# A change to a kernel

A Trainium2 kernel in raw Bass. Each change is traced through the code before it is run; then its result is given, and at the end why.

## The inputs

The reference program's inputs, by name, type and shape:

~~~text
x: float32 [50000, 160]
src: int32 [50000]
dst: int32 [50000]
edge_attr_32: float32 [50000, 32]
node_vec1: float32 [50000, 1]
L0_gnn_W1: float32 [64, 8, 64]
L0_gnn_W2: float32 [32, 8, 64]
L0_gnn_W3: float32 [64, 8, 32]
L0_gnn_W4: float32 [32, 8, 32]
L0_gnn_Wm: float32 [160, 160]
L0_gnn_bm: float32 [160]
L0_gnn_Wu: float32 [320, 160]
L0_gnn_bu: float32 [160]
~~~

## The kernel

This version passes the check below.

~~~python
from contextlib import ExitStack
import concourse.bass as bass
from concourse import mybir
F32 = mybir.dt.float32
BF16 = mybir.dt.bfloat16
I32 = mybir.dt.int32
U32 = mybir.dt.uint32
ALU = mybir.AluOpType
ACT = mybir.ActivationFunctionType
P = 128
TILES = 4
M2 = 8
GE = P * TILES
D = 160
NS, NV, DE = 64, 32, 32
NQ = 12
NPROD = 22
USES = 7
EPS = 1e-5
def shift(group, by, m=2):
    j, u = group
    return j + (u + by) // m, (u + by) % m
def number(group, m=2):
    return group[0] * m + group[1]
def at_least(group, least, m=2):
    return not isinstance(group[0], int) or number(group, m) >= least
def run_slots(engine, slot, first, last, loop_from, loop_to, m=2):
    assert loop_from % m == 0 and loop_to % m == 0
    for s in range(first, loop_from):
        slot((s // m, s % m))
    with engine.Fori(loop_from // m, loop_to // m) as j:
        for u in range(m):
            slot((j, u))
    for s in range(loop_to, last):
        slot((s // m, s % m))
def build(nc, x, x_t, dst_idx, src_idx, src_row, edge_attr, w1, w2, w3, w4, wm_t, wu, bu, ident, select,
          sum_select, lower, trash, out):
    n_nodes = x.shape[0]
    n_groups = dst_idx.shape[0]
    n_rows = (n_nodes + 2 * P - 1) // P * P
    full = n_nodes // GE
    rest = (n_nodes - full * GE) // TILES
    n_out = full + (rest > 0)
    assert rest * TILES + full * GE == n_nodes
    agg = nc.dram_tensor("agg", [n_rows, D], F32, kind="Internal").ap()
    with ExitStack() as ctx:
        def sb(name, shape, dt=F32):
            return ctx.enter_context(nc.sbuf_tensor(name, shape, dt))
        def two(name, shape, dt=F32):
            return [sb(f"{name}{u}", shape, dt) for u in range(2)]
        def sem(name):
            return ctx.enter_context(nc.semaphore(name))
        ident_sb = sb("ident_sb", [P, P])
        ident_bf = sb("ident_bf", [P, P], BF16)
        select_sb = sb("select_sb", [3 * DE, NQ * P], BF16)
        sum_sb = sb("sum_sb", [P, NV])
        lower_sb = sb("lower_sb", [P, P])
        trash_sb = sb("trash_sb", [P, TILES])
        ones_bf = sb("ones_bf", [P, 1], BF16)
        w1_sb = sb("w1_sb", [P, 4, NS])
        w2_sb = sb("w2_sb", [P, 2, NS])
        w3_sb = sb("w3_sb", [P, P])
        w4_sb = sb("w4_sb", [P, 2, NV])
        wc_s = sb("wc_s", [P, D])
        wc_v = sb("wc_v", [97, D])
        wux_sb = sb("wux_sb", [D // 2 + 1, 2, D])
        zeros = sb("zeros", [P, 14 * D])
        dst_sb = two("dst_sb", [P, TILES], I32)
        src_sb = two("src_sb", [P, TILES], I32)
        row_sb = two("row_sb", [P, TILES, P], I32)
        e_sb = two("e_sb", [P, TILES, DE])
        e_low = sb("e_low", [P, TILES, DE])
        e3 = two("e3", [P, TILES, 3, DE], BF16)
        xg = two("xg", [P, TILES, D])
        spread = sb("spread", [P, TILES, 4, P])
        eT = two("eT", [3 * DE, GE], BF16)
        XY = two("XY", [P, 6, GE])
        prod = two("prod", [P, NPROD, GE])
        S_sb = two("S_sb", [P, GE])
        V_sb = two("V_sb", [97, GE])
        same = two("same", [P, TILES, P])
        same_low = two("same_low", [P, TILES, P], BF16)
        msg = two("msg", [P, TILES, D])
        summed = two("summed", [P, 2, 2 * D + 2])
        to_trash = sb("to_trash", [P, TILES])
        moved = sb("moved", [P, TILES])
        row_idx = two("row_idx", [P, TILES], I32)
        stage = prod[0][:, :, :].rearrange("p n e -> p (n e)")
        wm_a, wm_b = stage[:, 0:225], stage[0:32, 225:450]
        wu2_a, wu2_b = stage[:, 450:610], stage[0:32, 610:770]
        select_st = stage[0:3 * DE, 1024:1024 + NQ * P]
        nodes = prod[0][:, :, :].rearrange("p n e -> p (n e)")
        nodes2 = prod[1][:, :, :].rearrange("p n e -> p (n e)")
        an = [nodes[:, b * 640:(b + 1) * 640] for b in range(4)]
        yn = [nodes[:, (4 + b) * 640:(5 + b) * 640] for b in range(4)]
        on = [nodes[:, (8 + b) * 640:(9 + b) * 640] for b in range(4)]
        xT = [nodes2[0:D // 2 + 1, b * 2 * GE:(b + 1) * 2 * GE].rearrange("k (h e) -> k h e", h=2)
              for b in range(M2)]
        stats = two("stats", [P, TILES, 6])
        mv = two("mv", [P, TILES, 2])
        eps_sb = sb("eps_sb", [P, 1])
        std = two("std", [P, TILES])
        rstd = two("rstd", [P, TILES])
        shift_n = two("shift_n", [P, TILES])
        ps = ctx.enter_context(nc.psum_tensor("ps", [P, 8, 512], F32))
        M_BANK, S_BANK, V_BANK, T_BANK, E_BANK = 0, 2, 3, 4, 6
        msg_ps = ps[:, M_BANK:M_BANK + 2, 0:2 * D]
        sum_ps = ps[:, M_BANK:M_BANK + 2, 0:2 * D + 2]
        consts_in = sem("consts_in")
        table_zero = [sem(f"table_zero{u}") for u in range(2)]
        dst_e_in = [sem(f"dst_e_in{u}") for u in range(2)]
        src_in = [sem(f"src_in{u}") for u in range(2)]
        x_gathered = [sem(f"x_gathered{u}") for u in range(2)]
        scattered = sem("scattered")
        xT_in = [sem(f"xT_in{b}") for b in range(M2)]
        agg_in = [sem(f"agg_in{b}") for b in range(M2)]
        nodes_out = [sem(f"nodes_out{b}") for b in range(M2)]
        e_rests = sem("e_rests")
        parts_added_pool = sem("parts_added_pool")
        same_low_done = sem("same_low_done")
        pool_passed = sem("pool_passed")
        wc_ready = sem("wc_ready")
        t_ready = sem("t_ready")
        e_ready = sem("e_ready")
        S_ready = sem("S_ready")
        V_ready = sem("V_ready")
        msg_ready = sem("msg_ready")
        summed_ready = sem("summed_ready")
        upd_ready = sem("upd_ready")
        x_spread = sem("x_spread")
        e_rounded = sem("e_rounded")
        scaled = sem("scaled")
        t_free = sem("t_free")
        S_copied = sem("S_copied")
        V_copied = sem("V_copied")
        msg_copied = sem("msg_copied")
        summed_copied = sem("summed_copied")
        std_done = sem("std_done")
        normed = sem("normed")
        setup_done = sem("setup_done")
        wc_copied = sem("wc_copied")
        multiplied = sem("multiplied")
        parts_added_dve = sem("parts_added_dve")
        same_done = sem("same_done")
        idx_step = sem("idx_step")
        ones_set = sem("ones_set")
        ln_step = sem("ln_step")
        dve_passed = sem("dve_passed")
        rstd_step = sem("rstd_step")
        LN = 9
        AHEAD = M2 - 1
        ZEROINGS = n_rows // P // 14
        DVE_SETUP = 10
        def hold(engine, passed):
            engine.sem_inc(passed, 1)
        block = ctx.enter_context(nc.Block())
        @block.sync
        def _(sp):
            for to, frm in (
                (select_st, select), (wm_a, wm_t[0:P, :]), (wm_b, wm_t[P:D, :]),
                (wu2_a, wu[D:D + P, :]), (wu2_b, wu[D + P:2 * D, :]),
                (ident_sb[:, :], ident), (sum_sb[:, :], sum_select), (lower_sb[:, :], lower),
                (trash_sb[:, :], trash), (wux_sb[0:D // 2, 0, :], wu[0:D // 2, :]),
                (wux_sb[0:D // 2, 1, :], wu[D // 2:D, :]), (wux_sb[D // 2:D // 2 + 1, 1, :], bu), (w3_sb[:, :], w3), (w4_sb[:, :, :], w4),
            ):
                sp.dma_start(to, frm).then_inc(consts_in, 16)
            sp.dma_start(w1_sb[:, :, :], w1).then_inc(consts_in, 16)
            sp.dma_start(w2_sb[:, :, :], w2).then_inc(consts_in, 16)
            def load_dst_e(g):
                if at_least(g, 2):
                    sp.wait_ge(x_gathered[g[1]], g[0] * 64)
                    sp.wait_ge(e_rests, number(g) * 2 - 2)
                sp.dma_start(dst_sb[g[1]][:, :], dst_idx[number(g), :, :]).then_inc(dst_e_in[g[1]], 16)
                sp.dma_start(e_sb[g[1]][:, :, :], edge_attr[number(g), :, :, :]).then_inc(dst_e_in[g[1]], 16)
            def zero_table(k):
                if k >= 2:
                    sp.wait_ge(table_zero[k % 2], 16 * (k // 2))
                sp.dma_start(agg.rearrange("(p k r) d -> p k (r d)", p=P, r=14)[:, k, :],
                             zeros[:, :]).then_inc(table_zero[k % 2], 16)
            def load_src(g):
                if at_least(g, 2):
                    sp.wait_ge(idx_step, number(g) * 3 - 3)
                sp.dma_start(src_sb[g[1]][:, :], src_idx[number(g), :, :]).then_inc(src_in[g[1]], 16)
                sp.dma_start(row_sb[g[1]][:, :, :],
                             src_row[number(g), :, :].to_broadcast([P, GE])
                             .rearrange("p (s e) -> p s e", s=TILES)).then_inc(src_in[g[1]], 16)
            def slot(s):
                if not isinstance(s[0], int) or 0 <= number(s) + 3 < n_groups:
                    load_dst_e(shift(s, 3))
                if not isinstance(s[0], int) or 0 <= number(s) < n_groups:
                    load_src(s)
                if isinstance(s[0], int) and number(s) < 3:
                    for k in range(ZEROINGS * (number(s) + 3) // 6, ZEROINGS * (number(s) + 4) // 6):
                        zero_table(k)
            sp.wait_ge(setup_done, 1)
            run_slots(sp, slot, -3, n_groups, 4, (n_groups - 3) // 2 * 2)
            def load_xT(c):
                if at_least(c, M2, M2):
                    sp.wait_ge(upd_ready, number(c, M2) - M2 + 1)
                sp.dma_start(xT[c[1]][0:D // 2, :, :], x_t[number(c, M2), :, :, :]).then_inc(xT_in[c[1]], 16)
            def load_agg(c):
                if at_least(c, 4, M2):
                    sp.wait_ge(ln_step, number(c, M2) * LN - 4 * LN + 1)
                parts = rest if isinstance(c[0], int) and number(c, M2) == full else P
                sp.dma_start(an[c[1] % 4][0:parts, :],
                             agg[bass.ds(number(c, M2) * GE, parts * TILES), :].rearrange("(p s) d -> p (s d)", s=TILES)
                             ).then_inc(agg_in[c[1]], 16)
            sp.wait_ge(ones_set, M2)
            for b in range(AHEAD):
                load_xT((0, b))
            sp.wait_ge(scattered, 16 * TILES * n_groups)
            def node_slot(c):
                load_agg(c)
                if not isinstance(c[0], int) or number(c, M2) + AHEAD < n_out:
                    load_xT(shift(c, AHEAD, M2))
            run_slots(sp, node_slot, 0, n_out, M2, (full - AHEAD) // M2 * M2, M2)
        @block.gpsimd
        def _(pool):
            def gather(g, q):
                if q == 0:
                    pool.wait_ge(dst_e_in[g[1]], g[0] * 32 + 32)
                    if at_least(g, 2):
                        pool.wait_ge(x_spread, number(g) * 4 - 4)
                hold(pool, pool_passed)
                nc.gpsimd.indirect_dma_start(
                    xg[g[1]][:, q, :], None, x,
                    bass.IndirectOffsetOnAxis(dst_sb[g[1]][:, q:q + 1].bitcast(U32), 0)
                ).then_inc(x_gathered[g[1]], 16)
            def e_rest(g, step):
                pool.wait_ge(e_rounded, number(g) * 2 + step + 1)
                high, mid, low = (e3[g[1]][:, :, k, :] for k in range(3))
                if step == 0:
                    if at_least(g, 1):
                        pool.wait_ge(e_rests, number(g) * 2)
                    nc.gpsimd.tensor_tensor(e_low[:, :, :], e_sb[g[1]][:, :, :], high, ALU.subtract).then_inc(e_rests, 1)
                else:
                    pool.wait_ge(e_rests, number(g) * 2 + 1)
                    nc.gpsimd.tensor_tensor(low, e_low[:, :, :], mid, ALU.subtract).then_inc(e_rests, 1)
            def add_parts(g, step):
                if step == 0:
                    pool.wait_ge(multiplied, number(g) * NQ + NQ + 2)
                else:
                    pool.wait_ge(parts_added_pool, number(g) * 2 + 1)
                total = prod[g[1]][:, 16, :]
                nc.gpsimd.tensor_tensor(total, total, prod[g[1]][:, 18 + 2 * step, :],
                                        ALU.add).then_inc(parts_added_pool, 1)
            def mask_same(g):
                pool.wait_ge(same_done, number(g) + 1)
                if at_least(g, 2):
                    pool.wait_ge(summed_ready, number(g) - 1)
                nc.gpsimd.tensor_tensor(same_low[g[1]][:, :, :], same[g[1]][:, :, :],
                                        lower_sb[:, :].unsqueeze(1).to_broadcast([P, TILES, P]),
                                        ALU.mult).then_inc(same_low_done, 1)
            def scatter(g, q):
                if q == 0:
                    pool.wait_ge(summed_copied, number(g) + 1)
                    pool.wait_ge(idx_step, number(g) * 3 + 3)
                if at_least(g, 1) or q:
                    pool.wait_ge(scattered, number(g) * 64 + q * 16)
                else:
                    for u in range(2):
                        pool.wait_ge(table_zero[u], 16 * ((ZEROINGS - u + 1) // 2))
                hold(pool, pool_passed)
                nc.gpsimd.indirect_dma_start(
                    agg, bass.IndirectOffsetOnAxis(row_idx[g[1]][:, q:q + 1].bitcast(U32), 0),
                    summed[g[1]][:, q // 2, q % 2 * D:(q % 2 + 1) * D], None, compute_op=ALU.add).then_inc(scattered, 16)
            pool.wait_ge(consts_in, 16 * 16)
            def slot(s):
                live = lambda d: not isinstance(s[0], int) or 0 <= number(s) + d < n_groups
                for q in range(TILES):
                    if live(-3):
                        scatter(shift(s, -3), q)
                    if live(2):
                        gather(shift(s, 2), q)
                    if q < 2 and live(-1):
                        add_parts(shift(s, -1), q)
                    if q == 2 and live(-1):
                        mask_same(shift(s, -1))
                    if q % 2 == 1 and live(2):
                        e_rest(shift(s, 2), q // 2)
            run_slots(pool, slot, -2, n_groups + 3, 4, (n_groups - 2) // 2 * 2)
            def node_slot(c):
                n = number(c, M2)
                parts = rest if isinstance(n, int) and n == full else P
                pool.wait_ge(normed, n + 1)
                hold(pool, pool_passed)
                pool.dma_start(out[bass.ds(n * GE, parts * TILES), :].rearrange("(p s) d -> p (s d)", s=TILES),
                               on[c[1] % 4][0:parts, :]).then_inc(nodes_out[c[1]], 16)
            run_slots(pool, node_slot, 0, n_out, M2, full // M2 * M2, M2)
            for b in range(M2):
                pool.wait_ge(nodes_out[b], 16 * ((n_out - b + M2 - 1) // M2))
        @block.scalar
        def _(act):
            act.wait_ge(consts_in, 16 * 16)
            half = 0.5 ** 0.5
            nc.scalar.mul(w1_sb[:, :, :], w1_sb[:, :, :], half / (64 * 8) ** 0.5).then_inc(scaled, 1)
            nc.scalar.mul(w2_sb[:, :, :], w2_sb[:, :, :], half / (3 * 32 * 8) ** 0.5).then_inc(scaled, 1)
            nc.scalar.mul(w3_sb[:, :], w3_sb[:, :], half / (64 * 8) ** 0.5).then_inc(scaled, 1)
            nc.scalar.mul(w4_sb[:, :, :], w4_sb[:, :, :], half / (32 * 8) ** 0.5).then_inc(scaled, 1)
            act.sem_inc(t_free, 2)
            def spread_x(g, k):
                if k == 0:
                    act.wait_ge(x_gathered[g[1]], g[0] * 64 + 64)
                    if at_least(g, 1):
                        act.wait_ge(t_ready, number(g) * USES - USES + 5)
                    frm = xg[g[1]][:, :, 0:NS].unsqueeze(2).to_broadcast([P, TILES, 2, NS])
                    to = spread[:, :, 0, :].rearrange("p q (r a) -> p q r a", r=2)
                else:
                    frm = xg[g[1]][:, :, NS + k - 1:D:3].unsqueeze(2).to_broadcast([P, TILES, 4, NV])
                    to = spread[:, :, k, :].rearrange("p q (r a) -> p q r a", r=4)
                nc.scalar.activation(to, frm, ACT.Copy).then_inc(x_spread, 1)
            def evacuate(g, k):
                if k == 0 and at_least(g, 2):
                    act.wait_ge(multiplied, number(g) * NQ - NQ + 2)
                act.wait_ge(t_ready, number(g) * USES + k + 1)
                bank = ps[:, T_BANK + (g[1] * USES + k) % 2, :]
                if k == 0:
                    to, frm = eT[g[1]][:, :], bank.bitcast(BF16)[0:3 * DE, 0:GE]
                else:
                    to, frm = XY[g[1]][:, k - 1, :], bank
                nc.scalar.activation(to, frm, ACT.Copy).then_inc(t_free, 1)
            def round_e(g, step):
                if step == 0:
                    act.wait_ge(dst_e_in[g[1]], g[0] * 32 + 32)
                    if at_least(g, 2):
                        act.wait_ge(t_ready, number(g) * USES - 2 * USES + 1)
                else:
                    act.wait_ge(e_rests, number(g) * 2 + 1)
                nc.scalar.activation(e3[g[1]][:, :, step, :], (e_low if step else e_sb[g[1]])[:, :, :],
                                     ACT.Copy).then_inc(e_rounded, 1)
            def copy_S(g):
                act.wait_ge(S_ready, number(g) + 1)
                if at_least(g, 2):
                    act.wait_ge(msg_ready, number(g) - 1)
                nc.scalar.activation(S_sb[g[1]][:, :], ps[:, S_BANK, :], ACT.Copy).then_inc(S_copied, 1)
            def copy_V(g):
                act.wait_ge(V_ready, number(g) + 1)
                if at_least(g, 2):
                    act.wait_ge(msg_ready, number(g) - 1)
                nc.scalar.activation(V_sb[g[1]][0:96, :], ps[0:96, V_BANK, :], ACT.Copy).then_inc(V_copied, 1)
            def copy_msg(g):
                act.wait_ge(msg_ready, number(g) + 1)
                if at_least(g, 2):
                    act.wait_ge(summed_ready, number(g) - 1)
                nc.scalar.activation(msg[g[1]][:, :, :].rearrange("p (a b) d -> p a (b d)", a=2), msg_ps,
                                     ACT.Copy).then_inc(msg_copied, 1)
            def copy_summed(g):
                act.wait_ge(summed_ready, number(g) + 1)
                if at_least(g, 2):
                    act.wait_ge(scattered, number(g) * 64 - 64)
                nc.scalar.activation(summed[g[1]][:, :, :], sum_ps, ACT.Copy).then_inc(summed_copied, 1)
            def slot(s):
                live = lambda d: not isinstance(s[0], int) or 0 <= number(s) + d < n_groups
                if live(0):
                    evacuate(s, 5)
                    evacuate(s, 6)
                if live(2):
                    round_e(shift(s, 2), 0)
                if live(1):
                    evacuate(shift(s, 1), 0)
                    for k in range(2):
                        spread_x(shift(s, 1), k)
                if live(-2):
                    copy_msg(shift(s, -2))
                if live(1):
                    for k in range(2, 4):
                        spread_x(shift(s, 1), k)
                if live(-2):
                    copy_summed(shift(s, -2))
                if live(2):
                    round_e(shift(s, 2), 1)
                if live(-1):
                    copy_V(shift(s, -1))
                if live(1):
                    evacuate(shift(s, 1), 1)
                if live(-1):
                    copy_S(shift(s, -1))
                if live(1):
                    for k in range(2, 5):
                        evacuate(shift(s, 1), k)
            run_slots(act, slot, -2, n_groups + 2, 4, (n_groups - 2) // 2 * 2)
            def node_slot(c):
                n, v = number(c, M2), c[1] % 2
                if at_least(c, 1, M2):
                    d = shift(c, -1, M2)
                    m, b = number(d, M2), d[1] % 4
                    parts = rest if isinstance(m, int) and m == full else P
                    act.wait_ge(rstd_step, m * 2 + 2)
                    if at_least(d, 4, M2):
                        stored = shift(d, -4, M2)
                        act.wait_ge(nodes_out[stored[1]], stored[0] * 16 + 16)
                    for q in range(TILES):
                        last = nc.scalar.activation(on[b][0:parts, q * D:(q + 1) * D], yn[b][0:parts, q * D:(q + 1) * D],
                                                    ACT.Identity, bias=shift_n[b % 2][0:parts, q:q + 1],
                                                    scale=rstd[b % 2][0:parts, q:q + 1])
                    last.then_inc(normed, 1)
                if not isinstance(n, int) or n < n_out:
                    parts = rest if isinstance(n, int) and n == full else P
                    act.wait_ge(ln_step, n * LN + LN)
                    if at_least(c, 2, M2):
                        act.wait_ge(rstd_step, n * 2 - 2)
                    nc.scalar.activation(std[v][0:parts], mv[v][0:parts, :, 1], ACT.Sqrt,
                                         bias=eps_sb[0:parts, :]).then_inc(std_done, 1)
            run_slots(act, node_slot, 0, n_out + 1, M2, full // M2 * M2, M2)
        @block.vector
        def _(dve):
            nc.vector.memset(zeros[:, :], 0.0).then_inc(setup_done, 1)
            nc.vector.memset(ones_bf[:, :], 1.0).then_inc(setup_done, 1)
            nc.vector.memset(eps_sb[:, :], EPS).then_inc(setup_done, 1)
            for u in range(2):
                nc.vector.memset(V_sb[u][96:97, :], 1.0).then_inc(setup_done, 1)
            dve.wait_ge(consts_in, 16 * 16)
            nc.vector.tensor_copy(ident_bf[:, :], ident_sb[:, :]).then_inc(setup_done, 1)
            nc.vector.tensor_copy(select_sb[:, :], select_st).then_inc(setup_done, 1)
            for h in range(2):
                half = wux_sb[0:D // 2, h, D // 2 * h:D // 2 * (h + 1)]
                nc.vector.scalar_tensor_tensor(half, ident_sb[0:D // 2, 0:D // 2], 2.0, half,
                                               ALU.mult, ALU.add).then_inc(setup_done, 1)
            dve.wait_ge(wc_ready, 1)
            nc.vector.tensor_copy(wc_s[:, :], ps[:, M_BANK, 0:D]).then_inc(wc_copied, 1)
            nc.vector.tensor_copy(wc_v[:, :], ps[0:97, M_BANK + 1, 0:D]).then_inc(wc_copied, 1)
            dve.wait_ge(setup_done, DVE_SETUP - 1)
            nc.vector.memset(to_trash[:, :], 0.0).then_inc(setup_done, 1)
            dve.sem_inc(multiplied, 2)
            def multiply(g, q):
                if q == 0:
                    if at_least(g, 2):
                        dve.wait_ge(S_ready, number(g) - 1)
                        dve.wait_ge(V_ready, number(g) - 1)
                    dve.wait_ge(t_free, number(g) * USES + 4)
                if q == 4:
                    dve.wait_ge(t_free, number(g) * USES + 7)
                if q == 6:
                    dve.wait_ge(t_free, number(g) * USES + 9)
                dve.wait_ge(e_ready, number(g) * NQ + q + 1)
                tiles = XY[g[1]]
                if q < 4:
                    count, first, frm = 1, q, tiles[:, 0:1, :]
                elif q < 6:
                    count, first, frm = 3, 4 + 3 * (q - 4), tiles[:, 1:4, :]
                else:
                    fours, i = divmod(q - 6, 3)
                    step = 4 + fours - (1 + i)
                    count, first, frm = 2, 10 + 2 * (q - 6), tiles[:, 1 + i:4 + fours + 1:step, :]
                edge = ps[:, E_BANK + q % 2, :].unsqueeze(1).to_broadcast([P, count, GE])
                nc.vector.tensor_tensor(prod[g[1]][:, first:first + count, :], frm, edge,
                                        ALU.mult).then_inc(multiplied, 1)
            def add_parts(g, step):
                if step == 0:
                    dve.wait_ge(multiplied, number(g) * NQ + 9 + 2)
                else:
                    dve.wait_ge(parts_added_dve, number(g) * 2 + 1)
                total = prod[g[1]][:, 10, :]
                nc.vector.tensor_tensor(total, total, prod[g[1]][:, 12 + 2 * step, :],
                                        ALU.add).then_inc(parts_added_dve, 1)
            def find_same(g):
                dve.wait_ge(src_in[g[1]], g[0] * 32 + 32)
                if at_least(g, 2):
                    dve.wait_ge(summed_ready, number(g) - 1)
                nc.vector.tensor_tensor(same[g[1]][:, :, :], row_sb[g[1]][:, :, :],
                                        src_sb[g[1]][:, :].unsqueeze(2).to_broadcast([P, TILES, P]),
                                        ALU.is_equal).then_inc(same_done, 1)
            def rows(g, step):
                n = number(g)
                if step == 1:
                    dve.wait_ge(idx_step, n * 3 + 1)
                    dve.wait_ge(summed_copied, n + 1)
                    nc.vector.scalar_tensor_tensor(moved[:, :].rearrange("p (a b) -> p a b", a=2),
                                                   summed[g[1]][:, :, 2 * D:2 * D + 2], 1.0,
                                                   to_trash[:, :].rearrange("p (a b) -> p a b", a=2),
                                                   ALU.min, ALU.mult).then_inc(idx_step, 1)
                    return
                if step == 2:
                    dve.wait_ge(idx_step, n * 3 + 2)
                    if at_least(g, 2):
                        dve.wait_ge(scattered, n * 64 - 64)
                    nc.vector.tensor_tensor(row_idx[g[1]][:, :], moved[:, :], src_sb[g[1]][:, :],
                                            ALU.add).then_inc(idx_step, 1)
                    return
                if at_least(g, 1):
                    dve.wait_ge(idx_step, n * 3)
                dve.wait_ge(src_in[g[1]], g[0] * 32 + 32)
                nc.vector.tensor_tensor(to_trash[:, :], trash_sb[:, :], src_sb[g[1]][:, :],
                                        ALU.subtract).then_inc(idx_step, 1)
            dve.wait_ge(setup_done, DVE_SETUP)
            def slot(s):
                live = lambda d: not isinstance(s[0], int) or 0 <= number(s) + d < n_groups
                for q in range(NQ):
                    if q in (1, 5) and live(-1):
                        add_parts(shift(s, -1), q // 5)
                    if q == 3 and live(-1):
                        find_same(shift(s, -1))
                    if q in (3, 8, 11) and live(-2):
                        rows(shift(s, -2), (3, 8, 11).index(q))
                    if live(0):
                        multiply(s, q)
            run_slots(dve, slot, 0, n_groups + 2, 4, n_groups // 2 * 2)
            dve.wait_ge(S_ready, n_groups)
            dve.wait_ge(V_ready, n_groups)
            for b in range(M2):
                nc.vector.memset(xT[b][:, 1, :], 1.0).then_inc(ones_set, 1)
            def node_slot(c):
                n, b, v = number(c, M2), c[1] % 4, c[1] % 2
                parts = rest if isinstance(n, int) and n == full else P
                y, st, m = yn[b][0:parts], stats[v][0:parts], mv[v][0:parts]
                if not isinstance(n, int) or n < n_out:
                    dve.wait_ge(upd_ready, n + 1)
                    dve.wait_ge(agg_in[c[1]], c[0] * 16 + 16)
                    if at_least(c, 4, M2):
                        dve.wait_ge(normed, n - 3)
                    nc.vector.tensor_tensor(y.rearrange("p (a e) -> p a e", a=2),
                                            ps[0:parts, 2 * b:2 * b + 2, 0:2 * D],
                                            an[b][0:parts].rearrange("p (a e) -> p a e", a=2),
                                            ALU.add).then_inc(ln_step, 1)
                if at_least(c, 1, M2):
                    d = shift(c, -1, M2)
                    k, w = number(d, M2), d[1] % 2
                    some = rest if isinstance(k, int) and k == full else P
                    dve.wait_ge(std_done, k + 1)
                    if at_least(d, 2, M2):
                        dve.wait_ge(normed, k - 1)
                    nc.vector.reciprocal(rstd[w][0:some], std[w][0:some]).then_inc(rstd_step, 1)
                    dve.wait_ge(rstd_step, k * 2 + 1)
                    nc.vector.scalar_tensor_tensor(shift_n[w][0:some], mv[w][0:some, :, 0], -1.0,
                                                   rstd[w][0:some], ALU.mult, ALU.mult).then_inc(rstd_step, 1)
                if not isinstance(n, int) or n < n_out:
                    dve.wait_ge(ln_step, n * LN + 1)
                    for q in range(TILES):
                        nc.vector.bn_stats(st[:, q, :], y[:, q * D:(q + 1) * D]).then_inc(ln_step, 1)
                    if at_least(c, 2, M2):
                        dve.wait_ge(rstd_step, n * 2 - 2)
                    for q in range(TILES):
                        dve.wait_ge(ln_step, n * LN + 2 + q)
                        hold(dve, dve_passed)
                        nc.vector.bn_aggr(m[:, q, :], st[:, q, :]).then_inc(ln_step, 1)
            run_slots(dve, node_slot, 0, n_out + 1, M2, full // M2 * M2, M2)
        @block.tensor
        def _(pe):
            pe.wait_ge(consts_in, 16 * 16)
            nc.tensor.matmul(ps[:, M_BANK, 0:D], wm_a[:, 0:P], wu2_a, start=True, stop=False)
            nc.tensor.matmul(ps[:, M_BANK, 0:D], wm_b[:, 0:P], wu2_b, start=False, stop=True)
            nc.tensor.matmul(ps[0:97, M_BANK + 1, 0:D], wm_a[:, P:225], wu2_a, start=True, stop=False)
            nc.tensor.matmul(ps[0:97, M_BANK + 1, 0:D], wm_b[:, P:225], wu2_b, start=False,
                             stop=True).then_inc(wc_ready, 1)
            pe.wait_ge(wc_copied, 2)
            pe.wait_ge(setup_done, DVE_SETUP)
            pe.wait_ge(scaled, 4)
            def bank_free(g, k):
                pe.wait_ge(t_free, number(g) * USES + k + 1)
            def transpose_x(g, k):
                pe.wait_ge(x_spread, number(g) * 4 + k + 1)
                bank_free(g, k + 1)
                for q in range(TILES):
                    last = nc.tensor.transpose(ps[:, T_BANK + (g[1] * USES + k + 1) % 2, q * P:(q + 1) * P],
                                               spread[:, q, k, :], ident_sb[:, :])
                last.then_inc(t_ready, 1)
            def transpose_e(g):
                pe.wait_ge(e_rests, number(g) * 2 + 2)
                bank_free(g, 0)
                bank = ps[:, T_BANK + g[1] * USES % 2, :].bitcast(BF16)
                for q in range(TILES):
                    last = nc.tensor.transpose(bank[0:3 * DE, q * P:(q + 1) * P],
                                               e3[g[1]][:, q, :, :].rearrange("p k c -> p (k c)"), ident_bf[:, :])
                last.then_inc(t_ready, 1)
            def times_w3(g, h):
                bank_free(g, 5 + h)
                nc.tensor.matmul(ps[:, T_BANK + (g[1] * USES + 5 + h) % 2, :], w3_sb[64 * h:64 * h + 64, :],
                                 XY[g[1]][64 * h:64 * h + 64, 0, :], start=True, stop=True).then_inc(t_ready, 1)
            def replicate(g, q):
                if q == 0:
                    pe.wait_ge(t_free, number(g) * USES + 3)
                pe.wait_ge(multiplied, number(g) * NQ + q + 1)
                nc.tensor.matmul(ps[:, E_BANK + q % 2, :], select_sb[:, q * P:(q + 1) * P], eT[g[1]][:, :],
                                 start=True, stop=True).then_inc(e_ready, 1)
            def contract(g, n):
                if n == 0:
                    pe.wait_ge(multiplied, number(g) * NQ + NQ + 2)
                    if at_least(g, 1):
                        pe.wait_ge(V_copied, number(g))
                        pe.wait_ge(S_copied, number(g))
                if n == 4:
                    pe.wait_ge(parts_added_dve, number(g) * 2 + 2)
                    pe.wait_ge(parts_added_pool, number(g) * 2 + 2)
                def scalars(quarter, k, half, start, stop):
                    tile, w = (k, w1_sb[:, k, :]) if k < 4 else (10 + 6 * (k - 4), w2_sb[:, k - 4, :])
                    return nc.tensor.matmul(ps[32 * quarter:32 * quarter + 32, S_BANK, :], w[:, 32 * half:32 * half + 32],
                                            prod[g[1]][:, tile, :], start=start, stop=stop)
                for i in range(3):
                    if n >= 4:
                        scalars(i, 3 * (n - 4) + i, 1, n == 4, n == 5)
                        continue
                    tile, w = (4 + 3 * n + i, w4_sb[:, n, :]) if n < 2 else (11 + 2 * (3 * (n - 2) + i), sum_sb[:, :])
                    vectors = nc.tensor.matmul(ps[32 * i:32 * i + 32, V_BANK, :], w, prod[g[1]][:, tile, :],
                                               start=n == 0, stop=n == 3)
                if n == 3:
                    vectors.then_inc(V_ready, 1)
                last = scalars(3, n, 0, n == 0, n == 5)
                if n == 5:
                    last.then_inc(S_ready, 1)
            def messages(g, first):
                pe.wait_ge(S_copied, number(g) + 1)
                pe.wait_ge(V_copied, number(g) + 1)
                if at_least(g, 1):
                    pe.wait_ge(summed_copied, number(g))
                for q in (first, first + 1):
                    to = msg_ps[:, q // 2, q % 2 * D:(q % 2 + 1) * D]
                    nc.tensor.matmul(to, S_sb[g[1]][:, q * P:(q + 1) * P], wc_s[:, :], start=True, stop=False)
                    last = nc.tensor.matmul(to, V_sb[g[1]][:, q * P:(q + 1) * P], wc_v[:, :], start=False, stop=True)
                if first:
                    last.then_inc(msg_ready, 1)
            def sum_same(g):
                pe.wait_ge(msg_copied, number(g) + 1)
                pe.wait_ge(same_done, number(g) + 1)
                pe.wait_ge(same_low_done, number(g) + 1)
                for q in range(TILES):
                    nc.tensor.matmul(msg_ps[:, q // 2, q % 2 * D:(q % 2 + 1) * D], same[g[1]][:, q, :],
                                     msg[g[1]][:, q, :], start=True, stop=True)
                for q in range(TILES):
                    last = nc.tensor.matmul(sum_ps[:, q // 2, 2 * D + q % 2:2 * D + q % 2 + 1], same_low[g[1]][:, q, :], ones_bf[:, :],
                                            start=True, stop=True)
                last.then_inc(summed_ready, 1)
            def slot(s):
                live = lambda d: not isinstance(s[0], int) or 0 <= number(s) + d < n_groups
                before, two_before, after = shift(s, -1), shift(s, -2), shift(s, 1)
                for q in range(NQ):
                    if live(0):
                        replicate(s, q)
                    if q == 0 and live(0):
                        times_w3(s, 0)
                        times_w3(s, 1)
                    if live(-2):
                        if q == 2:
                            messages(two_before, 0)
                    if q == 2 and live(1):
                        transpose_e(after)
                    if live(-1):
                        for k in {4: (0,), 5: (1,), 6: (2,), 7: (3,), 9: (4, 5)}.get(q, ()):
                            contract(before, k)
                    if live(-2):
                        if q == 4:
                            messages(two_before, 2)
                        if q == 5:
                            sum_same(two_before)
                    if live(1):
                        for k in {7: (0,), 10: (1, 2), 11: (3,)}.get(q, ()):
                            transpose_x(after, k)
            run_slots(pe, slot, -1, n_groups + 2, 4, (n_groups - 1) // 2 * 2)
            pe.wait_ge(summed_copied, n_groups)
            pe.wait_ge(ones_set, M2)
            def node_slot(c):
                b = c[1] % 4
                pe.wait_ge(xT_in[c[1]], c[0] * 16 + 16)
                if at_least(c, 4, M2):
                    pe.wait_ge(ln_step, number(c, M2) * LN - 4 * LN + 1)
                for q in range(TILES):
                    to = ps[:, 2 * b + q // 2, q % 2 * D:(q % 2 + 1) * D]
                    columns = xT[c[1]][:, :, q * P:(q + 1) * P]
                    nc.tensor.matmul(to, columns[0:D // 2, 0, :], wux_sb[0:D // 2, 0, :], start=True, stop=False)
                    last = nc.tensor.matmul(to, columns[:, 1, :], wux_sb[:, 1, :], start=False, stop=True)
                last.then_inc(upd_ready, 1)
            run_slots(pe, node_slot, 0, n_out, M2, full // M2 * M2, M2)
def constants(n_nodes):
    import numpy as np
    r = np.arange(P)
    component = np.zeros((NQ, P), np.int64)
    for k in range(4):
        component[k] = 2 * k + r // 64
    for f in range(2):
        component[4 + f] = 4 * f + r // 32
        for i in range(3):
            component[6 + 3 * f + i] = 8 + 3 * (4 * f + r // 32) + i
    select = (np.arange(3 * DE)[:, None] % DE == component.reshape(1, -1)).astype(np.float32)
    sum_select = (r[:, None] % NV == np.arange(NV)[None, :]).astype(np.float32)
    lower = (r[:, None] < r[None, :]).astype(np.float32)
    trash = np.repeat((n_nodes + r)[:, None], TILES, 1).astype(np.float32)
    return {"ident": np.eye(P, dtype=np.float32), "select": select, "sum_select": sum_select,
            "lower": lower, "trash": trash}
def kernel(x, src, dst, edge_attr_32, node_vec1, L0_gnn_W1, L0_gnn_W2, L0_gnn_W3, L0_gnn_W4,
           L0_gnn_Wm, L0_gnn_bm, L0_gnn_Wu, L0_gnn_bu):
    import numpy as np
    import concourse.bacc as bacc
    from concourse.bass_utils import run_bass_kernel_spmd
    x, src, dst, e = (np.asarray(a) for a in (x, src, dst, edge_attr_32))
    W1, W2, W3, W4, Wm, bm, Wu, bu = (np.asarray(a) for a in (
        L0_gnn_W1, L0_gnn_W2, L0_gnn_W3, L0_gnn_W4, L0_gnn_Wm, L0_gnn_bm, L0_gnn_Wu, L0_gnn_bu))
    n_nodes, n_edges = x.shape[0], src.shape[0]
    groups = (n_edges + GE - 1) // GE
    pad = groups * GE - n_edges
    src_p = np.concatenate([src, np.full(pad, n_nodes, src.dtype)])
    dst_p = np.concatenate([dst, np.zeros(pad, dst.dtype)])
    e_p = np.concatenate([e, np.zeros((pad, DE), e.dtype)])
    vec = 64 + 3 * np.arange(NV)[None, :] + np.arange(3)[:, None]
    rows = np.concatenate([Wm[32:64]] * 3 + [Wm[0:32], Wm[vec.reshape(-1)], bm[None, :]])
    node_groups = (n_nodes + GE - 1) // GE
    x_p = np.concatenate([x, np.zeros((node_groups * GE - n_nodes, D), x.dtype)])
    arrays = {
        "x": x,
        "x_t": x_p.reshape(node_groups, P, TILES, 2, D // 2).transpose(0, 4, 3, 2, 1)
               .reshape(node_groups, D // 2, 2, GE),
        "dst_idx": dst_p.reshape(groups, P, TILES),
        "src_idx": src_p.reshape(groups, P, TILES),
        "src_row": src_p.reshape(groups, P, TILES).transpose(0, 2, 1).reshape(groups, 1, GE),
        "edge_attr": e_p.reshape(groups, P, TILES, DE),
        "w1": W1.transpose(1, 0, 2).reshape(4, P, NS).transpose(1, 0, 2),
        "w2": W2.transpose(1, 0, 2).reshape(2, P, NS).transpose(1, 0, 2),
        "w3": W3.reshape(64, 2, P).transpose(1, 0, 2).reshape(P, P),
        "w4": W4.transpose(1, 0, 2).reshape(2, P, NV).transpose(1, 0, 2),
        "wm_t": rows.T,
        "wu": Wu,
        "bu": bu.reshape(1, D),
        **constants(n_nodes),
    }
    nc = bacc.Bacc("TRN2", target_bir_lowering=False, num_devices=1)
    feeds, aps = {}, []
    for name, a in arrays.items():
        a = np.ascontiguousarray(a)
        feeds[f"in_{name}"] = a
        aps.append(nc.dram_tensor(f"in_{name}", a.shape, mybir.dt.from_np(a.dtype), kind="ExternalInput").ap())
    out = nc.dram_tensor("out", [n_nodes, D], F32, kind="ExternalOutput").ap()
    build(nc, *aps, out)
    result = run_bass_kernel_spmd(nc, [feeds], core_ids=[0])
    return result.results[0]["out"]
~~~

## The check

Each version is built for the chip and then run in the instruction-level simulator with its race detector on. The run must end, and the outputs must be finite and agree with the reference within bounds. A version can fail by a data race, a semaphore race, a deadlock, NaN or inf, wrong values, a read of memory that it has not written, or a refusal by the build. The simulator fills memory that was never written with NaN and refuses most reads of bytes that still belong to an earlier tile.

## Change 1, to the kernel above

~~~diff
--- before.py
+++ after.py
@@ -63,8 +63,9 @@
         w4_sb = sb("w4_sb", [P, 2, NV])
         wc_s = sb("wc_s", [P, D])
         wc_v = sb("wc_v", [97, D])
-        wux_sb = sb("wux_sb", [D // 2 + 1, 2, D])
-        zeros = sb("zeros", [P, 14 * D])
+        wux_a = sb("wux_a", [P, D])
+        wux_b = sb("wux_b", [P, D])
+        start_rows = sb("start_rows", [P, 14 * D])
         dst_sb = two("dst_sb", [P, TILES], I32)
         src_sb = two("src_sb", [P, TILES], I32)
         row_sb = two("row_sb", [P, TILES, P], I32)
@@ -94,8 +95,7 @@
         an = [nodes[:, b * 640:(b + 1) * 640] for b in range(4)]
         yn = [nodes[:, (4 + b) * 640:(5 + b) * 640] for b in range(4)]
         on = [nodes[:, (8 + b) * 640:(9 + b) * 640] for b in range(4)]
-        xT = [nodes2[0:D // 2 + 1, b * 2 * GE:(b + 1) * 2 * GE].rearrange("k (h e) -> k h e", h=2)
-              for b in range(M2)]
+        xT = [nodes2[:, b * 640:(b + 1) * 640] for b in range(M2)]
         stats = two("stats", [P, TILES, 6])
         mv = two("mv", [P, TILES, 2])
         eps_sb = sb("eps_sb", [P, 1])
@@ -107,7 +107,8 @@
         msg_ps = ps[:, M_BANK:M_BANK + 2, 0:2 * D]
         sum_ps = ps[:, M_BANK:M_BANK + 2, 0:2 * D + 2]
         consts_in = sem("consts_in")
-        table_zero = [sem(f"table_zero{u}") for u in range(2)]
+        start_rows_in = sem("start_rows_in")
+        table_set = [sem(f"table_set{u}") for u in range(2)]
         dst_e_in = [sem(f"dst_e_in{u}") for u in range(2)]
         src_in = [sem(f"src_in{u}") for u in range(2)]
         x_gathered = [sem(f"x_gathered{u}") for u in range(2)]
@@ -143,25 +144,27 @@
         parts_added_dve = sem("parts_added_dve")
         same_done = sem("same_done")
         idx_step = sem("idx_step")
-        ones_set = sem("ones_set")
         ln_step = sem("ln_step")
         dve_passed = sem("dve_passed")
         rstd_step = sem("rstd_step")
         LN = 9
+        CONSTS = 18
         AHEAD = M2 - 1
-        ZEROINGS = n_rows // P // 14
-        DVE_SETUP = 10
+        PIECES = n_rows // P // 14
+        DVE_SETUP = 9
         def hold(engine, passed):
             engine.sem_inc(passed, 1)
         block = ctx.enter_context(nc.Block())
         @block.sync
         def _(sp):
+            sp.dma_start(start_rows[:, :].rearrange("p (r d) -> p r d", r=14),
+                         bu.unsqueeze(0).to_broadcast([P, 14, D])).then_inc(start_rows_in, 16)
             for to, frm in (
                 (select_st, select), (wm_a, wm_t[0:P, :]), (wm_b, wm_t[P:D, :]),
                 (wu2_a, wu[D:D + P, :]), (wu2_b, wu[D + P:2 * D, :]),
                 (ident_sb[:, :], ident), (sum_sb[:, :], sum_select), (lower_sb[:, :], lower),
-                (trash_sb[:, :], trash), (wux_sb[0:D // 2, 0, :], wu[0:D // 2, :]),
-                (wux_sb[0:D // 2, 1, :], wu[D // 2:D, :]), (wux_sb[D // 2:D // 2 + 1, 1, :], bu), (w3_sb[:, :], w3), (w4_sb[:, :, :], w4),
+                (trash_sb[:, :], trash), (wux_a[:, :], wu[0:P, :]),
+                *((wux_b[32 * q:32 * q + 32, :], wu[P:D, :]) for q in range(TILES)), (w3_sb[:, :], w3), (w4_sb[:, :, :], w4),
             ):
                 sp.dma_start(to, frm).then_inc(consts_in, 16)
             sp.dma_start(w1_sb[:, :, :], w1).then_inc(consts_in, 16)
@@ -172,11 +175,11 @@
                     sp.wait_ge(e_rests, number(g) * 2 - 2)
                 sp.dma_start(dst_sb[g[1]][:, :], dst_idx[number(g), :, :]).then_inc(dst_e_in[g[1]], 16)
                 sp.dma_start(e_sb[g[1]][:, :, :], edge_attr[number(g), :, :, :]).then_inc(dst_e_in[g[1]], 16)
-            def zero_table(k):
+            def start_table(k):
                 if k >= 2:
-                    sp.wait_ge(table_zero[k % 2], 16 * (k // 2))
+                    sp.wait_ge(table_set[k % 2], 16 * (k // 2))
                 sp.dma_start(agg.rearrange("(p k r) d -> p k (r d)", p=P, r=14)[:, k, :],
-                             zeros[:, :]).then_inc(table_zero[k % 2], 16)
+                             start_rows[:, :]).then_inc(table_set[k % 2], 16)
             def load_src(g):
                 if at_least(g, 2):
                     sp.wait_ge(idx_step, number(g) * 3 - 3)
@@ -190,14 +193,14 @@
                 if not isinstance(s[0], int) or 0 <= number(s) < n_groups:
                     load_src(s)
                 if isinstance(s[0], int) and number(s) < 3:
-                    for k in range(ZEROINGS * (number(s) + 3) // 6, ZEROINGS * (number(s) + 4) // 6):
-                        zero_table(k)
-            sp.wait_ge(setup_done, 1)
+                    for k in range(PIECES * (number(s) + 3) // 6, PIECES * (number(s) + 4) // 6):
+                        start_table(k)
+            sp.wait_ge(start_rows_in, 16)
             run_slots(sp, slot, -3, n_groups, 4, (n_groups - 3) // 2 * 2)
             def load_xT(c):
                 if at_least(c, M2, M2):
                     sp.wait_ge(upd_ready, number(c, M2) - M2 + 1)
-                sp.dma_start(xT[c[1]][0:D // 2, :, :], x_t[number(c, M2), :, :, :]).then_inc(xT_in[c[1]], 16)
+                sp.dma_start(xT[c[1]], x_t[number(c, M2), :, :]).then_inc(xT_in[c[1]], 16)
             def load_agg(c):
                 if at_least(c, 4, M2):
                     sp.wait_ge(ln_step, number(c, M2) * LN - 4 * LN + 1)
@@ -205,7 +208,8 @@
                 sp.dma_start(an[c[1] % 4][0:parts, :],
                              agg[bass.ds(number(c, M2) * GE, parts * TILES), :].rearrange("(p s) d -> p (s d)", s=TILES)
                              ).then_inc(agg_in[c[1]], 16)
-            sp.wait_ge(ones_set, M2)
+            sp.wait_ge(S_ready, n_groups)
+            sp.wait_ge(V_ready, n_groups)
             for b in range(AHEAD):
                 load_xT((0, b))
             sp.wait_ge(scattered, 16 * TILES * n_groups)
@@ -259,12 +263,12 @@
                     pool.wait_ge(scattered, number(g) * 64 + q * 16)
                 else:
                     for u in range(2):
-                        pool.wait_ge(table_zero[u], 16 * ((ZEROINGS - u + 1) // 2))
+                        pool.wait_ge(table_set[u], 16 * ((PIECES - u + 1) // 2))
                 hold(pool, pool_passed)
                 nc.gpsimd.indirect_dma_start(
                     agg, bass.IndirectOffsetOnAxis(row_idx[g[1]][:, q:q + 1].bitcast(U32), 0),
                     summed[g[1]][:, q // 2, q % 2 * D:(q % 2 + 1) * D], None, compute_op=ALU.add).then_inc(scattered, 16)
-            pool.wait_ge(consts_in, 16 * 16)
+            pool.wait_ge(consts_in, 16 * CONSTS)
             def slot(s):
                 live = lambda d: not isinstance(s[0], int) or 0 <= number(s) + d < n_groups
                 for q in range(TILES):
@@ -291,7 +295,7 @@
                 pool.wait_ge(nodes_out[b], 16 * ((n_out - b + M2 - 1) // M2))
         @block.scalar
         def _(act):
-            act.wait_ge(consts_in, 16 * 16)
+            act.wait_ge(consts_in, 16 * CONSTS)
             half = 0.5 ** 0.5
             nc.scalar.mul(w1_sb[:, :, :], w1_sb[:, :, :], half / (64 * 8) ** 0.5).then_inc(scaled, 1)
             nc.scalar.mul(w2_sb[:, :, :], w2_sb[:, :, :], half / (3 * 32 * 8) ** 0.5).then_inc(scaled, 1)
@@ -404,18 +408,17 @@
             run_slots(act, node_slot, 0, n_out + 1, M2, full // M2 * M2, M2)
         @block.vector
         def _(dve):
-            nc.vector.memset(zeros[:, :], 0.0).then_inc(setup_done, 1)
             nc.vector.memset(ones_bf[:, :], 1.0).then_inc(setup_done, 1)
             nc.vector.memset(eps_sb[:, :], EPS).then_inc(setup_done, 1)
             for u in range(2):
                 nc.vector.memset(V_sb[u][96:97, :], 1.0).then_inc(setup_done, 1)
-            dve.wait_ge(consts_in, 16 * 16)
+            dve.wait_ge(consts_in, 16 * CONSTS)
             nc.vector.tensor_copy(ident_bf[:, :], ident_sb[:, :]).then_inc(setup_done, 1)
             nc.vector.tensor_copy(select_sb[:, :], select_st).then_inc(setup_done, 1)
-            for h in range(2):
-                half = wux_sb[0:D // 2, h, D // 2 * h:D // 2 * (h + 1)]
-                nc.vector.scalar_tensor_tensor(half, ident_sb[0:D // 2, 0:D // 2], 2.0, half,
-                                               ALU.mult, ALU.add).then_inc(setup_done, 1)
+            nc.vector.scalar_tensor_tensor(wux_a[:, 0:P], ident_sb[:, :], 2.0, wux_a[:, 0:P],
+                                           ALU.mult, ALU.add).then_inc(setup_done, 1)
+            nc.vector.scalar_tensor_tensor(wux_b[:, P:D], sum_sb[:, :], 2.0, wux_b[:, P:D],
+                                           ALU.mult, ALU.add).then_inc(setup_done, 1)
             dve.wait_ge(wc_ready, 1)
             nc.vector.tensor_copy(wc_s[:, :], ps[:, M_BANK, 0:D]).then_inc(wc_copied, 1)
             nc.vector.tensor_copy(wc_v[:, :], ps[0:97, M_BANK + 1, 0:D]).then_inc(wc_copied, 1)
@@ -495,10 +498,6 @@
                     if live(0):
                         multiply(s, q)
             run_slots(dve, slot, 0, n_groups + 2, 4, n_groups // 2 * 2)
-            dve.wait_ge(S_ready, n_groups)
-            dve.wait_ge(V_ready, n_groups)
-            for b in range(M2):
-                nc.vector.memset(xT[b][:, 1, :], 1.0).then_inc(ones_set, 1)
             def node_slot(c):
                 n, b, v = number(c, M2), c[1] % 4, c[1] % 2
                 parts = rest if isinstance(n, int) and n == full else P
@@ -536,7 +535,7 @@
             run_slots(dve, node_slot, 0, n_out + 1, M2, full // M2 * M2, M2)
         @block.tensor
         def _(pe):
-            pe.wait_ge(consts_in, 16 * 16)
+            pe.wait_ge(consts_in, 16 * CONSTS)
             nc.tensor.matmul(ps[:, M_BANK, 0:D], wm_a[:, 0:P], wu2_a, start=True, stop=False)
             nc.tensor.matmul(ps[:, M_BANK, 0:D], wm_b[:, 0:P], wu2_b, start=False, stop=True)
             nc.tensor.matmul(ps[0:97, M_BANK + 1, 0:D], wm_a[:, P:225], wu2_a, start=True, stop=False)
@@ -646,7 +645,6 @@
                             transpose_x(after, k)
             run_slots(pe, slot, -1, n_groups + 2, 4, (n_groups - 1) // 2 * 2)
             pe.wait_ge(summed_copied, n_groups)
-            pe.wait_ge(ones_set, M2)
             def node_slot(c):
                 b = c[1] % 4
                 pe.wait_ge(xT_in[c[1]], c[0] * 16 + 16)
@@ -654,9 +652,10 @@
                     pe.wait_ge(ln_step, number(c, M2) * LN - 4 * LN + 1)
                 for q in range(TILES):
                     to = ps[:, 2 * b + q // 2, q % 2 * D:(q % 2 + 1) * D]
-                    columns = xT[c[1]][:, :, q * P:(q + 1) * P]
-                    nc.tensor.matmul(to, columns[0:D // 2, 0, :], wux_sb[0:D // 2, 0, :], start=True, stop=False)
-                    last = nc.tensor.matmul(to, columns[:, 1, :], wux_sb[:, 1, :], start=False, stop=True)
+                    rows = slice(32 * q, 32 * q + 32)
+                    nc.tensor.matmul(to, xT[c[1]][:, q * P:(q + 1) * P], wux_a[:, :], start=True, stop=False)
+                    last = nc.tensor.matmul(to, xT[c[1]][rows, TILES * P:D * TILES], wux_b[rows, :],
+                                            start=False, stop=True)
                 last.then_inc(upd_ready, 1)
             run_slots(pe, node_slot, 0, n_out, M2, full // M2 * M2, M2)
 def constants(n_nodes):
@@ -692,11 +691,13 @@
     vec = 64 + 3 * np.arange(NV)[None, :] + np.arange(3)[:, None]
     rows = np.concatenate([Wm[32:64]] * 3 + [Wm[0:32], Wm[vec.reshape(-1)], bm[None, :]])
     node_groups = (n_nodes + GE - 1) // GE
-    x_p = np.concatenate([x, np.zeros((node_groups * GE - n_nodes, D), x.dtype)])
+    x_p = np.concatenate([x, np.zeros((node_groups * GE - n_nodes, D), x.dtype)]
+                         ).reshape(node_groups, P, TILES, D)
     arrays = {
         "x": x,
-        "x_t": x_p.reshape(node_groups, P, TILES, 2, D // 2).transpose(0, 4, 3, 2, 1)
-               .reshape(node_groups, D // 2, 2, GE),
+        "x_t": np.concatenate([
+            x_p[..., :P].transpose(0, 3, 2, 1).reshape(node_groups, P, GE),
+            x_p[..., P:].transpose(0, 2, 3, 1).reshape(node_groups, P, P)], axis=2),
         "dst_idx": dst_p.reshape(groups, P, TILES),
         "src_idx": src_p.reshape(groups, P, TILES),
         "src_row": src_p.reshape(groups, P, TILES).transpose(0, 2, 1).reshape(groups, 1, GE),
~~~

### Trace

1. The diff, hunk by hunk.
 - Buffers: `wux_sb` [81,2,160] becomes `wux_a` and `wux_b`, each [128,160]; `zeros` becomes `start_rows`, same shape.
 - `xT[b]` becomes `nodes2[:, b*640:(b+1)*640]`, all 128 partitions.
 - Semaphores: `start_rows_in` is new, `table_zero` becomes `table_set`, `ones_set` goes. `CONSTS = 18`, `DVE_SETUP = 9`.
 - SP: a broadcast load of `bu`, five loads for `wux_a`/`wux_b`, new start waits, and a new wait before `load_xT`.
 - Pool, ACT, DVE, PE: `16 * CONSTS`; DVE loses the memset of `zeros` and the memsets of `xT`.
 - DVE: two new `scalar_tensor_tensor`. PE: new node matmuls with K=128 and K=32.
 - Host: `x_t` is [groups, 128, 640].

2. Space. `wux_sb` took 2*160*4 = 1280 bytes per partition; `wux_a` plus `wux_b` take 640+640 = 1280. `start_rows` equals `zeros`. There is no growth.

3. Does `CONSTS` equal the DMA count? Tuple entries: select, wm_a, wm_b, wu2_a, wu2_b (5), ident, sum, lower (8), trash (9), wux_a (10), four wux_b (14), w3, w4 (16); then w1, w2 give 18. 18*16 = 288, and every waiter uses `16 * CONSTS`. The full total is required, so no partial count can pass it. The `bu` load increments only `start_rows_in`. Counts agree.

4. `setup_done` increments before the to_trash memset: ones_bf 1, eps 2, V_sb two → 4, ident_bf 5, select_sb 6, two scalar_tensor_tensor 8. The wait is `DVE_SETUP - 1` = 8, then to_trash gives 9, and the later waits use 9. In the old version: 5+2+2 = 9, plus 1 = 10. Both agree. SP formerly waited `setup_done >= 1`; that is removed, and nothing on SP uses it otherwise.

5. `bu` load: on the host `bu.reshape(1, D)`, so the AP is [1,160]. `bu.unsqueeze(0)` gives [1,1,160]; `to_broadcast([P, 14, D])` gives [128,14,160]. Does the shape suit? Existing uses: `lower_sb.unsqueeze(1)` gives [P,1,P], broadcast to [P,TILES,P], and `src_row[...]` of [1,GE] broadcasts to [P,GE] as a DRAM source. Both dims here have size 1 before expansion, so steps 0,0,1 result. The destination `start_rows[:, :].rearrange("p (r d) -> p r d", r=14)` has matching shape. The source repeats, which the Trainium skill's page DMA: Bandwidth & Descriptors allows. Slowest dim 128 on both sides; 14 descriptors per partition is small.

6. Who writes `start_rows` before `start_table(k)` reads? The load increments to 16; SP waits `start_rows_in >= 16` before `run_slots`. Same-queue order is not relied on. Closed by that wait.

7. Is the start value counted once per table row? `agg` starts at bu and scatter accumulates. The pieces cover `(p k r)` with r=14 and k = 0..PIECES-1, as before. Pool's first scatter waits `table_set[u] >= 16*((PIECES-u+1)//2)`, the totals for even and odd k. Node phase adds `ps` plus `an`, so bu enters once; the ones row formerly carried it. Trash rows get bu also, but nothing outputs them. Rows up to n_nodes are covered by n_rows. Rest group: `agg[full*GE : +rest*TILES]`, inside. The algebra holds.

8. `wux_a`: `wu[0:P,:]` is [128,160]. `wux_b[32q:32q+32]` gets `wu[P:D]`, 32 rows, four copies. Then `wux_a[:,0:128] += 2 I`: row i, column i. For `wux_b`, columns P..D += 2*sum_sb, where `sum_sb[r, v] = (r % 32 == v)`, shape [128,32]: row 32q+j gets 2 at column 128+j. That is 2x on columns 128..159. Correct. Does anything alter sum_sb first? It is only a DMA constant. The old halves did 2I over rows 0..79 and 80..159, same total. Operands: both in SBUF, fp32, starting at partition 0, so quadrants match. In-place output and input have identical patterns.

9. Order of these on DVE against PE: PE waits `setup_done >= 9` before going on, and node matmuls come later in PE's stream. Closed.

10. `x_t` layout. First part: `x_p[..., :P]` is [G,128p,4s,128d]; transpose (0,3,2,1) gives [G,d,s,p], reshape [G,128,512]: column s*128+p. Second: `x_p[..., P:]` is [G,p,s,32]; transpose (0,2,3,1) gives [G,s,32,p], reshape [G,128,128]: row 32s+j, column p. Concatenated on axis 2: 640 columns. `load_xT` takes `x_t[number, :, :]` = [128,640] into `xT[b]` [128,640]. The number may be a loop value; integer indexing was used so before.

11. PE reads `xT[:, q*P:(q+1)*P]` as lhsT [K=128, M=128] and rhs wux_a [128,160]; then `xT[rows, 512:640]`: `TILES*P` = 512, `D*TILES` = 640, giving [32,128], with rhs `wux_b[rows,:]` [32,160]. Output `ps[:, 2b+q//2, (q%2)*160 : +160]`, 128 partitions. So output row p for q is node p*4+q: `y` reads [p, (s d)] with a = bank, matching.

12. Base partition 96 for q=3: row position 96 with K=32. Existing `times_w3` uses bases 0 and 64. Is 96 legal? The Trainium skill's page TensorE: Matmul & The Clock Gate lists row starts 0/32/64/96 and K=32 slices, with lhsT and rhs starting together; here both start at 32q. Does the builder derive the tile position from the base? `times_w3` passes no position at 64, so derivation exists for that base. Whether the builder has a special treatment for 96 is not shown; the existing outputs at `ps[32*quarter...]` with quarter 3 use column base 96 without an argument.

13. Row tiles and the bank rule. The PSUM page says different row tiles must not access one bank at the same time, else PSUM_COLLISION. Here q=0: K=128 matmul, then K=32 at rows 0; q=1: K=128, then K=32 at row 32, into the same bank. Between any two K=32 matmuls a K=128 matmul occupies all row groups, so two different row tiles of one tiling mode never sit adjacent. The 128-row and 32-row pair share rows: group overlap. q=3's last (row 96) is followed by the next node's K=128. The measured collision concerns row tiles of one tiling mode. `start=True` on the second half-bank clears the bank's bits after the first half's group has finished, so no open group suffers. Closed in order, with some remnant doubt over modes. M=128 with 128 columns and K=32 uses a 32x128 tile.

14. `xT` storage moved. `nodes2` is prod[1] with 22*512 = 11264 columns; xT uses 8*640 = 5120, i.e. tiles 0..9 (10*512 = 5120 exactly). Formerly 8*1024 = 8192 columns. Last users: contract of odd groups (PE), DVE multiply and DVE/Pool adds. SP now waits `S_ready >= n_groups` and `V_ready >= n_groups`. S_ready follows contract n=5, the last prod read, on PE; V_ready follows n=3. PE matmuls complete in program order. Do writers finish? contract n=0 waits all multiplies, n=4 waits both adds. So SP sees all prod access ended through S_ready. Reads of tile 10+ are unaffected anyway.

15. Does removing DVE's waits expose prod[0]? Node `an`, `yn`, `on` lie in `nodes`. `load_agg` on SP follows `scattered` for all groups, and also S/V. DVE writes `yn` after `upd_ready` and `agg_in`; the latter follows SP's waits. PE's node phase waits `xT_in`, so also follows. ACT writes `on` after rstd. Covered.

16. Removed `ones_set` on PE: `xT_in` at c[0]*16+16 orders the reads. PSUM: banks 0..7 reused by node matmuls. PE waits `summed_copied >= n_groups` for banks 0,1; V and S banks 2,3 were released how? copy_S and copy_V precede messages, which PE waited for. T banks 4,5: ACT evacuates all, and multiply depends on t_free; PE waited multiplied for the last group. E banks 6,7: read by DVE multiply, and contract n=0 waited for all. So the old `ones_set` was not needed here, and `summed_copied` stays.

17. Does the removed order on DVE's tail matter? rows(step 2) of the last groups run before DVE's node phase in program order; Pool's scatter gates SP. `ln_step` and others are unchanged. Semaphore order: multiple waiters on S_ready with single PE incrementer; SP waiting for it is a new monotone wait. `xT` reload in `load_xT` waits `upd_ready >= n-8+1`, covering PE reads of the previous use.

18. Deadlock: SP waits S_ready after issuing every edge load; PE needs only these loads, those of the constants and other engines. Pool's scatter relies on table_set, already issued. No cycle. Startup: select_st and wm_a stage in prod[0]; DVE and PE read them before multiply; `start_rows` is separate.

19. Uninitialized bytes: xT fully written, 128 x 640; the rest group is zero padded on the host. wux_b is full on all four quadrants.

20. Forecast: no fault stands. The riskiest access is SP's `load_xT` over the prod[1] tiles, closed by `sp.wait_ge(S_ready, n_groups)`; the residual doubt is the K=32 matmul at row base 96.

Verdict before the run: it passes the check (chance of passing: 80 in 100).

### Result

The version failed with a data race.

~~~text
PsumBankConflict: PSUM bank conflict (core 0): PE WRITE(ps) and the earlier PE WRITE(ps) both use PSUM bank 0, partitions 0-31, and nothing orders them: the earlier instruction is PE instruction #7258 and engine PE is only synchronized with PE instructions through #7256. PSUM collision: two Tensor Engine matmuls from different row tiles (stationary operands at SBUF partitions 0 and 32, tiling mode 32x128) write the same PSUM bank quadrant (partitions 0-127 and 0-127) without ordering. The PE array runs different row tiles of one tiling mode concurrently; on trn2 this is NRT error 1004 (PSUM_COLLISION) at 4 or more fp32 columns per matmul and silently wrong sums at 1-2 columns.
Prior Instruction I-3998 :  PE Matmult out=[dt.float32@ps_set:[[4096, 128], [1, 160]]] in=[dt.float32@wux_b_set:[[160, 32], [1, 160]], dt.float32@prod1_set+512:[[11264, 32], [1, 128]]] start_tensor_calc=False stop_tensor_calc=True tile_size=(32, 128) tile_position=(0, 0) 
Current Instruction I-4000 :  PE Matmult out=[dt.float32@ps_set+160:[[4096, 128], [1, 160]]] in=[dt.float32@wux_b_set+5120:[[160, 32], [1, 160]], dt.float32@prod1_set+360960:[[11264, 32], [1, 128]]] start_tensor_calc=False stop_tensor_calc=True tile_size=(32, 128) tile_position=(32, 0) 
~~~

## Trying a fix

The message names two PE writes to bank 0: I-3998, `wux_b` rows from partition 0, tile position (0, 0), and I-4000, rows from 32, position (32, 0), both of size (32, 128). They are the K=32 matmuls for `q` 0 and 1, which the change's `rows = slice(32 * q, 32 * q + 32)` puts on different row tiles, while `2 * b + q // 2` gives them one bank. PE is synchronized only through #7256, before #7258. The K=128 matmul between them orders nothing for the detector, contrary to step 13. For `q` 2 and 3, rows 64 and 96 have the same fault in bank `2 * b + 1`. A repair must make PE wait for the first row tile in each bank to complete. Issuing `q` as 0, 2, 1, 3 lets one completion serve both banks and keeps the 128-row layout.

~~~diff
--- before.py
+++ after.py
@@ -148,4 +148,5 @@
         dve_passed = sem("dve_passed")
         rstd_step = sem("rstd_step")
+        row_tiles_done = sem("row_tiles_done")
         LN = 9
         CONSTS = 18
@@ -651,10 +652,14 @@
                 if at_least(c, 4, M2):
                     pe.wait_ge(ln_step, number(c, M2) * LN - 4 * LN + 1)
-                for q in range(TILES):
+                for q in (0, 2, 1, 3):
                     to = ps[:, 2 * b + q // 2, q % 2 * D:(q % 2 + 1) * D]
                     rows = slice(32 * q, 32 * q + 32)
                     nc.tensor.matmul(to, xT[c[1]][:, q * P:(q + 1) * P], wux_a[:, :], start=True, stop=False)
+                    if q == 1:
+                        pe.wait_ge(row_tiles_done, number(c, M2) + 1)
                     last = nc.tensor.matmul(to, xT[c[1]][rows, TILES * P:D * TILES], wux_b[rows, :],
                                             start=False, stop=True)
+                    if q == 2:
+                        last.then_inc(row_tiles_done, 1)
                 last.then_inc(upd_ready, 1)
             run_slots(pe, node_slot, 0, n_out, M2, full // M2 * M2, M2)
~~~

Each node group increments `row_tiles_done` once, at `q` 2, and waits for group number plus one before the K=32 matmul of `q` 1. Matmuls complete in order, so this also covers `q` 0; `q` 3 follows the wait. The next use of the banks follows `ln_step`, hence `upd_ready`. Each accumulation group still closes before another opens in its bank. The remaining risks are whether the detector credits earlier PE work with that increment, and a hidden numerical fault. Chance of passing: 86 in 100.

The patched version passed the check.

The run confirms that one wait on `row_tiles_done` per node group satisfies the check in both banks of the group, with base 96 kept; the patched version was not run on a chip. The patch cures the fault and keeps the 128-row layout. It gives up a possible overlap: the closing matmul of `q` = 1 also waits for that of `q` = 2, which writes the other bank. No run tested the reordering and the wait apart. The try's "A repair must make PE wait" is too strong: a layout in which the matmuls of one bank start at one row base, as before the change, needs no such wait.

## Why change 1 failed

The rule that decides the case is in the message and on the Trainium skill's PSUM page: different row tiles may not access one bank at once, and software must synchronize them. Disjoint columns do not help. Before the change both node matmuls started at partition 0, with K of 80 and 81. The page measured error 1004 for unordered row tiles; whether a 128-row matmul between them prevents overlap on a chip is not run.

The trace in hindsight. Step 13 went wrong. It stated the right rule, then closed it with "a K=128 matmul occupies all row groups, so two different row tiles of one tiling mode never sit adjacent". That adjacency matters was assumed, while the PSUM page asks software for synchronization. The printed code would have shown the gap: `last.then_inc(upd_ready, 1)` stood outside the loop over `q`, and the loop held no wait.

`times_w3` was no precedent for sharing a bank. It does use bases 0 and 64, but its two calls write different T banks.

Step 12's doubt over base 96 is settled only as far as the builder and simulator go: the patched version keeps `q` = 3. The other counts, such as 18 for `CONSTS` (288 for `16 * CONSTS`) and 9 for `DVE_SETUP`, recount correctly.

To carry over. When a change slices matmul operands by 32-partition rows, list for each matmul its row base, its PSUM bank and the 32-partition quadrants that it writes. Two different row tiles of one tiling mode that write one bank and quadrant need a completion wait or an explicit drain between them, and neither PE order nor a full-array matmul in between satisfies the checker.
